# A change to a kernel

A Trainium2 kernel in Tile. Each change is traced through the code before it is run; then its result is given, and at the end why.

## The inputs

From the reference program:

~~~python
kernel_name = 'mk_macaron_d2_jaxref_r8_5c5668'
~~~

The reference program's inputs, by name, type and shape:

~~~text
L0_attn_x: float32 [4, 512, 128]
L0_attn_W_q: float32 [1024, 128]
L0_attn_W_k: float32 [1024, 128]
L0_attn_W_v: float32 [1024, 128]
L0_attn_W_o: float32 [128, 1024]
L0_ffn_Wg: float32 [128, 8]
L0_ffn_bg: float32 [8]
L0_ffn_W1: float32 [8, 128, 512]
L0_ffn_b1: float32 [8, 512]
L0_ffn_W2: float32 [8, 512, 128]
L0_ffn_b2: float32 [8, 128]
L1_attn_W_Q: float32 [128, 128]
L1_attn_W_K: float32 [128, 128]
L1_attn_W_V: float32 [128, 128]
L1_attn_W_K_prime: float32 [128, 128]
L1_attn_W_O: float32 [128, 128]
L1_attn_alpha: float32 []
L1_ffn_Wqkv: float32 [6, 128, 3072]
L1_ffn_q_scale: float32 [6, 64]
L1_ffn_k_scale: float32 [6, 64]
L1_ffn_Wo: float32 [6, 1024, 128]
L1_ffn_ln_g: float32 [6, 128]
L1_ffn_ln_b: float32 [6, 128]
L1_ffn_W1: float32 [6, 128, 682]
L1_ffn_b1: float32 [6, 682]
L1_ffn_W2: float32 [6, 341, 128]
L1_ffn_b2: float32 [6, 128]
~~~

## The kernel

This version passes the check below.

~~~python
import math
from functools import partial
from contextlib import ExitStack, contextmanager
import numpy as np
import concourse.bass as bass
import concourse.tile as tile
from concourse import mybir
F32 = mybir.dt.float32
FR = mybir.dt.float32r
BF16 = mybir.dt.bfloat16
AF = mybir.ActivationFunctionType
ALU = mybir.AluOpType
AX = mybir.AxisListType
NB, T, D = 4, 512, 128
DEPTH, HEADS, DH, WIN = 6, 16, 64, 32
NPAIR = HEADS // 2
NBLK = T // 128
E0, H0 = 8, 512
NEG = -1.0e30
LA = 3
def f32(ap):
    return ap.bitcast(F32)
class Net:
    def __init__(self, ctx, tc, t):
        self.tc, self.nc, self.t = tc, tc.nc, t
        en = ctx.enter_context
        self.cp = en(tc.tile_pool(name="cp", bufs=1))
        self.sb = self.ps = None
        self.dr = en(tc.tile_pool(name="dr", bufs=3, space=bass.MemoryType.DRAM))
        self.n = 0
        self.wd, self.saved = [], {}
        self.consts()
    @contextmanager
    def phase(self, name, px, lnset=True):
        self.px, self.lnset = px, lnset
        with self.tc.tile_pool(name=f"sb{name}", bufs=2) as sb, self.tc.tile_pool(
            name=f"ps{name}", bufs=1, space=bass.MemoryType.PSUM
        ) as ps:
            self.sb, self.ps = sb, ps
            yield
    def uid(self, s):
        self.n += 1
        return f"{s}{self.n}"
    def S(self, tag, shape, dt=F32, bufs=None):
        return self.sb.tile(shape, dt, tag=tag, name=self.uid(tag), bufs=bufs)
    def P(self, tag, bufs, shape=(128, 512)):
        return self.ps.tile(list(shape), F32, tag=tag, name=self.uid(tag), bufs=bufs)
    def PX(self, shape=(128, 512)):
        return self.P(*self.px, shape)
    def C(self, name, shape, dt=F32):
        return self.cp.tile(shape, dt, tag=name, name=name)
    def consts(self):
        nc, t = self.nc, self.t
        self.ident = self.C("ident", [128, 128])
        nc.sync.dma_start(self.ident, t["c_ident"])
        self.identb = self.C("identb", [128, 128], BF16)
        nc.vector.tensor_copy(self.identb, self.ident)
        cen = self.C("cen0", [128, 128])
        nc.sync.dma_start(cen, t["c_center"])
        self.cen = self.C("cen", [128, 128], FR)
        nc.vector.tensor_copy(self.cen, cen)
        self.ones = self.C("ones", [128, 128])
        nc.vector.memset(self.ones, 1.0 / 128.0)
        self.eps = self.C("eps", [128, 1])
        nc.vector.memset(self.eps, 1e-5)
        self.lnb = self.C("lnb", [128, 1])
        nc.vector.memset(self.lnb, 15.0 * math.log(2.0))
        self.mask = self.C("mask", [128, 2, 64], BF16)
        m32 = self.C("mask32", [128, 2, 64])
        nc.sync.dma_start(m32, t["c_mask"])
        nc.vector.tensor_copy(self.mask, m32)
        self.rope = self.C("rope", [128, NBLK, 8, 32])
        nc.sync.dma_start(self.rope, t["c_rope"])
        self.X = [self.C(f"x{b}", [128, T + 1]) for b in range(NB)]
        for b in range(NB):
            nc.vector.memset(self.X[b][:, 0:1], 0.0)
    def mm3(self, out, lh, ll, rh, rl, start=True, stop=True):
        mm = self.nc.tensor.matmul
        mm(out, lhsT=lh, rhs=rh, start=start, stop=False)
        mm(out, lhsT=lh, rhs=rl, start=False, stop=False)
        mm(out, lhsT=ll, rhs=rh, start=False, stop=stop)
    def split_shifted(self, b, tag, bufs=None):
        nc, x = self.nc, self.X[b]
        hi = self.S(tag + "h", [128, T], FR, bufs)
        lo = self.S(tag + "l", [128, T], FR, bufs)
        for r, o in ((slice(0, 64), 1), (slice(64, 128), 0)):
            nc.vector.tensor_copy(hi[r], x[r, o : o + T])
            nc.gpsimd.tensor_tensor(lo[r], x[r, o : o + T], f32(hi[r]), ALU.subtract)
        return hi, lo
    def split_plain(self, b, tag):
        nc, x = self.nc, self.X[b]
        hi = self.S(tag + "h", [128, T], FR, 1)
        lo = self.S(tag + "l", [128, T], FR, 1)
        nc.vector.tensor_copy(hi, x[:, 1 : T + 1])
        nc.gpsimd.tensor_tensor(lo, x[:, 1 : T + 1], f32(hi), ALU.subtract)
        return hi, lo
    def norm_from_split(self, hi, lo, g=None, bias=None, tag="xn"):
        nc = self.nc
        xc = self.PX()
        nc.tensor.matmul(xc, lhsT=self.cen, rhs=hi, start=True, stop=False)
        nc.tensor.matmul(xc, lhsT=self.cen, rhs=lo, start=False, stop=True)
        sq = self.S("ft", [128, T], bufs=3)
        qi = nc.scalar.activation(sq, xc, AF.Square)
        if self.lnset:
            with self.tc.issue_after(qi.ins):
                nc.scalar.preload_act_table_set("natural_log_exp_and_others")
        vp = self.PX()
        nc.tensor.matmul(vp, lhsT=self.ones, rhs=sq, start=True, stop=True)
        lnv = self.S("ft", [128, T], bufs=3)
        nc.scalar.activation(lnv, vp, AF.Ln, bias=self.eps)
        nc.scalar.activation(lnv, lnv, AF.Exp, scale=-0.5)
        xn = self.S("ft", [128, T], bufs=3)
        nc.vector.tensor_tensor(xn, xc, lnv, ALU.mult)
        if g is not None:
            nc.vector.tensor_scalar(xn, xn, g, bias, ALU.mult, ALU.add)
        return xn
    def split(self, src, tag, bufs=None):
        nc = self.nc
        hi = self.S(tag + "h", [128, T], FR, bufs)
        lo = self.S(tag + "l", [128, T], FR, bufs)
        nc.vector.tensor_copy(hi, src)
        nc.gpsimd.tensor_tensor(lo, src, f32(hi), ALU.subtract)
        return hi, lo
    def lt_prepare(self, l):
        nc, t = self.nc, self.t
        self.wd.append([self.dr.tile([128, 2, 512], F32, tag=f"wd{l}_{c}", name=f"wd{l}_{c}", bufs=1) for c in range(8)]
                       + [self.dr.tile([128, 2, 1152], F32, tag=f"wf{l}", name=f"wf{l}", bufs=1)])
        def plain(src, dst, n):
            raw = self.S("wraw", [128, 512])
            nc.sync.dma_start(raw[:, 0:n], src)
            wt = self.S("wprep", [128, 2, 512], FR)
            nc.scalar.copy(wt[:, 0, 0:n], raw[:, 0:n])
            nc.gpsimd.tensor_tensor(wt[:, 1, 0:n], raw[:, 0:n], f32(wt[:, 0, 0:n]), ALU.subtract)
            nc.sync.dma_start(dst, f32(wt[:, :, 0:n]))
        def fused(half):
            vo = self.S("wvo", [128, 4, 2, 128], bufs=1)
            nc.sync.dma_start(vo, t["wvo"][l, :, 4 * half : 4 * half + 4])
            for e in range(2):
                p = self.PX()
                r = slice(64 * e, 64 * e + 64)
                for j in range(4):
                    nc.tensor.matmul(p[:, 128 * j : 128 * j + 128], lhsT=vo[r, j, 0, :], rhs=vo[r, j, 1, :], start=True, stop=True)
                wt = self.S("wprep", [128, 2, 512], FR)
                nc.scalar.copy(wt[:, 0, :], p)
                nc.vector.tensor_tensor(wt[:, 1, :], p, f32(wt[:, 0, :]), ALU.subtract)
                nc.sync.dma_start(self.wd[l][4 + 2 * half + e], f32(wt))
        tasks = [partial(plain, t["wqk"][l, :, c * 512 : (c + 1) * 512], self.wd[l][c], 512) for c in range(4)]
        tasks += [partial(fused, half) for half in range(2)]
        tasks += [partial(plain, t["wffn"][l, :, 384 * c : 384 * c + 384], self.wd[l][8][:, :, 384 * c : 384 * c + 384], 384) for c in range(3)]
        return tasks
    def load512(self, l, c):
        wt = self.S("w512", [128, 2, 512], FR, bufs=10)
        self.nc.sync.dma_start(f32(wt), self.wd[l][c])
        return wt
    def lt_small(self, w, l):
        nc, t = self.nc, self.t
        col = self.S("wcol", [128, 9])
        nc.sync.dma_start(col, t["wcol"][l])
        w["col"] = col
        sc = self.S("wsc", [128, 8, 32], bufs=1)
        nc.sync.dma_start(sc, t["wsc"][l : l + 1].to_broadcast([128, 8, 32]))
        w["sc"] = sc
    def lt_table(self, w):
        tab = self.S("wtab", [128, NBLK, 8, 32], bufs=1)
        self.nc.gpsimd.tensor_tensor(tab, self.rope, w["sc"].unsqueeze(1).to_broadcast([128, NBLK, 8, 32]), ALU.mult)
        w["tab"] = tab
    def lt_ffn_weights(self, w, l):
        wf = self.S("wf", [128, 2, 1152], FR, bufs=1)
        self.nc.sync.dma_start(f32(wf), self.wd[l][8])
        w["ffn"] = wf
    def proj(self, w, b, i, hl):
        nc = self.nc
        hi, lo = hl
        cs = slice(128 * i, 128 * i + 128)
        hat = []
        ss = self.S("ss", [128, 2, 16])
        for z in range(2):
            h = self.S(f"hat{z}", [128, 16, 64], bufs=3)
            r = self.S("rot", [128, 16, 64], bufs=2)
            sq = self.S("sq", [128, 2, 16, 32], bufs=2)
            for half in range(2):
                p = self.PX()
                wt = w["qk"][2 * z + half]
                self.mm3(p, hi[:, cs], lo[:, cs], wt[:, 0, :], wt[:, 1, :])
                p3 = p.rearrange("p (h i) -> p h i", h=16)
                nc.scalar.activation(sq[:, half], p3, AF.Square)
                own = slice(32 * half, 32 * half + 32)
                oth = slice(32 - 32 * half, 64 - 32 * half)
                tb = lambda kk: w["tab"][:, i, 4 * z + kk : 4 * z + kk + 1, :].to_broadcast([128, 16, 32])
                nc.vector.tensor_tensor(h[:, :, own], p3, tb(2 * half), ALU.mult)
                nc.vector.tensor_tensor(r[:, :, oth], p3, tb(2 * half + 1), ALU.mult)
            nc.vector.tensor_reduce(ss[:, z, :], sq.rearrange("p a h i -> p h a i"), AX.XY, ALU.add)
            nc.gpsimd.tensor_tensor(h, h, r, ALU.add)
            hat.append(h)
        ssc = self.S("ssc", [128, 32])
        nc.vector.tensor_scalar(ssc, ss.rearrange("p a h -> p (a h)"), 1e-24, None, ALU.max)
        y = self.S("rn", [128, 2, 16])
        y2 = y.rearrange("p a h -> p (a h)")
        nc.scalar.activation(y2, ssc, AF.Ln, scale=float(2.0**30))
        nc.scalar.activation(y2, y2, AF.Exp, scale=-0.5, bias=self.lnb)
        u = self.S("rnu", [128, 32])
        nc.vector.tensor_tensor(u, y2, y2, ALU.mult)
        nc.vector.tensor_tensor(u, u, ssc, ALU.mult)
        nc.vector.tensor_scalar(u, u, -0.5, 1.5, ALU.mult, ALU.add)
        nc.vector.tensor_tensor(y2, y2, u, ALU.mult)
        for z in range(2):
            nc.gpsimd.tensor_tensor(hat[z], hat[z], y[:, z, :].unsqueeze(2).to_broadcast([128, 16, 64]), ALU.mult)
        return hat
    def vproj(self, w, i, hl):
        nc = self.nc
        hi, lo = hl
        cs = slice(128 * i, 128 * i + 128)
        base = self.vcur
        nxt = self.dr.tile([160, 2048], F32, tag="vd", name=self.uid("vd"))
        for c, wt in enumerate(w["vo"]):
            half, e = divmod(c, 2)
            p = self.PX()
            self.mm3(p, hi[:, cs], lo[:, cs], wt[:, 0, :], wt[:, 1, :])
            vs = self.S("vs", [128, 512], bufs=3)
            nc.scalar.copy(vs, p)
            c0 = 1024 * e + 512 * half
            nc.sync.dma_start(base[32:160, c0 : c0 + 512], vs)
            nc.sync.dma_start(nxt[0:32, c0 : c0 + 512], vs[96:128, :])
        V = [self.S("V", [128, 1024], bufs=6) for _ in range(4)]
        for wdw in range(4):
            src = base[32 * wdw : 32 * wdw + 64, :].rearrange("j (e n) -> e j n", e=2)
            nc.sync.dma_start(V[wdw], src)
        self.vcur = nxt
        return V
    def trans(self, hat, prev):
        nc = self.nc
        qT = self.S("qT", [128, 8, 128])
        kT = self.S("kT", [128, 8, 160], bufs=2)
        for z, dst in ((1, kT[:, :, 32:160]), (0, qT)):
            for g in range(2):
                p = self.P("t", 2, (128, 4, 128))
                for j in range(4):
                    pr = 4 * g + j
                    nc.tensor.transpose(p[:, j, :], hat[z][:, 2 * pr : 2 * pr + 2, :].rearrange("p h d -> p (h d)"), self.ident)
                nc.scalar.copy(dst[:, 4 * g : 4 * g + 4, :], p)
        if prev is not None:
            nc.gpsimd.tensor_scalar(kT[:, :, 0:32], prev[:, :, 128:160], 1.0, 0.0, ALU.mult, ALU.add)
        return qT, kT
    def scores(self, qT, kT, first):
        nc = self.nc
        Pm = self.S("Pm", [128, 8, 2, 64])
        sm = self.S("sm", [128, 8, 2])
        for e in range(2):
            s = self.P("s", 2, (128, 8, 64))
            m = 1 if first else 0
            nc.tensor.matmul(s, lhsT=self.identb, rhs=self.mask[:, m : m + 1, :].to_broadcast([128, 8, 64]), start=True, stop=True, skip_group_check=True)
            r = slice(64 * e, 64 * e + 64)
            for p in range(8):
                for w in range(4):
                    c0 = 32 if (first and w == 0) else 0
                    nc.tensor.matmul(
                        s[32 * w : 32 * w + 32, p, c0:64], lhsT=qT[r, p, 32 * w : 32 * w + 32],
                        rhs=kT[r, p, 32 * w + c0 : 32 * w + 64], start=False, stop=True,
                        tile_position=(64 * e, 32 * w), skip_group_check=True)
            mx = self.S("mx", [128, 8])
            nc.vector.tensor_reduce(mx, s, AX.X, ALU.max)
            nc.vector.tensor_tensor(Pm[:, :, e, :], s, mx.unsqueeze(2).to_broadcast([128, 8, 64]), ALU.subtract)
            nc.scalar.activation(Pm[:, :, e, :], Pm[:, :, e, :], AF.Exp, scale=8.0)
            nc.vector.tensor_reduce(sm[:, :, e], Pm[:, :, e, :], AX.X, ALU.add)
        nc.vector.reciprocal(sm, sm)
        nc.gpsimd.tensor_tensor(Pm, Pm, sm.unsqueeze(3).to_broadcast([128, 8, 2, 64]), ALU.mult)
        return Pm
    def attend(self, b, i, Pm, V):
        nc = self.nc
        PT = self.S("PT", [128, 8, 128])
        for g in range(2):
            p = self.P("t", 2, (128, 4, 128))
            for j in range(4):
                nc.tensor.transpose(p[:, j, :], Pm[:, 4 * g + j].rearrange("p e k -> p (e k)"), self.ident)
            nc.scalar.copy(PT[:, 4 * g : 4 * g + 4, :], p)
        o = self.P("o", 1, (128, 128))
        for p in range(8):
            for w in range(4):
                nc.tensor.matmul(
                    o[32 * w : 32 * w + 32, :], lhsT=PT[:, p, 32 * w : 32 * w + 32], rhs=V[w][:, 128 * p : 128 * p + 128],
                    start=(p == 0), stop=(p == 7), tile_position=(0, 32 * w), skip_group_check=True)
        ob = self.S("ob", [128, 128])
        nc.scalar.copy(ob, o)
        pt = self.P("t", 2, (128, 4, 128))
        nc.tensor.transpose(pt[:, 0, :], ob, self.ident)
        xs = self.X[b][:, 1 + 128 * i : 129 + 128 * i]
        nc.vector.tensor_tensor(xs, pt[:, 0, :], xs, ALU.add)
    def ffn_steps(self, w, b):
        nc = self.nc
        st = {}
        def norm():
            hi, lo = self.split_shifted(b, "xn", 1)
            xn = self.norm_from_split(hi, lo, w["col"][:, 6:7], w["col"][:, 7:8])
            st["x"] = self.split(xn, "xn", 1)
            st["h"] = []
        def inner():
            xh, xl = st["x"]
            for c in range(3):
                ps = []
                for k in (3 + c, c):
                    p = self.PX()
                    ws = slice(128 * k, 128 * k + 128)
                    self.mm3(p, w["ffn"][:, 0, ws], w["ffn"][:, 1, ws], xh, xl)
                    ps.append(p)
                gl = self.S("ft", [128, T], bufs=3)
                gi = nc.scalar.activation(gl, ps[0], AF.Gelu, bias=w["col"][:, 3 + c : 4 + c])
                pr = self.S("ft", [128, T], bufs=3)
                nc.vector.scalar_tensor_tensor(pr, ps[1], w["col"][:, c : c + 1], gl, ALU.add, ALU.mult)
                st["h"].append(self.split(pr, f"ph{c}", 1))
            with self.tc.issue_after(gi.ins):
                nc.scalar.preload_act_table_set("natural_log_exp_and_others")
        def outer():
            y = self.PX()
            for c in range(3):
                ws = slice(768 + 128 * c, 896 + 128 * c)
                h, l = st["h"][c]
                self.mm3(y, w["ffn"][:, 0, ws], w["ffn"][:, 1, ws], h, l, c == 0, c == 2)
            x = self.X[b][:, 1 : T + 1]
            nc.vector.scalar_tensor_tensor(x, y, w["col"][:, 8:9], x, ALU.add, ALU.add)
        return [norm, inner, outer]
    def local_transformer(self, depth=DEPTH):
        nc = self.nc
        self.vcur = self.dr.tile([160, 2048], F32, tag="vd", name=self.uid("vd"))
        z = self.S("vs", [128, 512], bufs=3)
        nc.vector.memset(z[0:32], 0.0)
        for c in range(4):
            nc.sync.dma_start(self.vcur[0:32, 512 * c : 512 * c + 512], z[0:32])
        seq = [(l, b, i) for l in range(depth) for b in range(NB) for i in range(NBLK)]
        W, hl, hats, Vs, qk, pm = {}, {}, {}, {}, {}, {}
        todo = []
        N = len(seq)
        nc.scalar.preload_act_table_set("natural_log_exp_and_others")
        last = (NB - 1, NBLK - 1)
        def load_qk(l, cs):
            if l < depth:
                w = W.setdefault(l, {"qk": [], "vo": []})
                w["qk"] += [self.load512(l, c) for c in cs]
        def load_vo(l):
            if l < depth:
                W[l]["vo"] = [self.load512(l, c) for c in range(4, 8)]
        load_qk(0, range(4))
        load_vo(0)
        self.lt_small(W[0], 0)
        for n in range(-LA, N):
            if n + LA < N:
                l, b, i = seq[n + LA]
                if i == 0:
                    hl[l, b] = self.split_shifted(b, "xs")
                if (b, i) == (0, 0):
                    self.lt_table(W[l])
                if (b, i) == (0, 3):
                    self.lt_ffn_weights(W[l], l)
                hats[n + LA] = self.proj(W[l], b, i, hl[l, b])
                if (b, i) == (3, 1):
                    load_qk(l + 1, range(2))
                    if l + 1 < depth:
                        self.lt_small(W[l + 1], l + 1)
                if (b, i) == last:
                    load_qk(l + 1, range(2, 4))
            if 0 <= n + 1 < N:
                l, b, i = seq[n + 1]
                qT, kT = self.trans(hats.pop(n + 1), qk[n][1] if i else None)
                qk[n + 1] = (qT, kT)
                qk.pop(n - 1, None)
                pm[n + 1] = self.scores(qT, kT, i == 0)
                Vs[n + 1] = self.vproj(W[l], i, hl[l, b])
                if (b, i) == last:
                    load_vo(l + 1)
            if n >= 0:
                l, b, i = seq[n]
                self.attend(b, i, pm.pop(n), Vs.pop(n))
                if todo:
                    todo.pop(0)()
                if i == NBLK - 1:
                    todo += self.ffn_steps(W[l], b)
        for s in todo:
            s()
    def normed(self, b, tag="xn"):
        hi, lo = self.split_plain(b, "sp")
        return self.norm_from_split(hi, lo, tag=tag)
    def enter_lt(self, b):
        nc = self.nc
        d = self.dr.tile([128, T], F32, tag=f"sv{b}", name=self.uid("sv"), bufs=1)
        x = self.X[b][:, 1 : T + 1]
        nc.sync.dma_start(d, x)
        xn = self.normed(b)
        nc.vector.tensor_copy(x, xn)
        self.saved[b] = d
    def leave_lt(self, out=None):
        nc = self.nc
        for b in range(NB):
            s = self.S("sv", [128, T])
            nc.sync.dma_start(s, self.saved[b])
            x = self.X[b][:, 1 : T + 1]
            nc.vector.scalar_tensor_tensor(x, x, 0.5, s, ALU.mult, ALU.add)
            if out is not None:
                nc.sync.dma_start(out[b], x)
    def moe_weights(self):
        nc, t = self.nc, self.t
        self.mw = []
        for e in range(E0):
            w = self.S("mw", [128, 2, 1024], FR, bufs=E0)
            for c in range(2):
                raw = self.S("wraw", [128, 512])
                nc.sync.dma_start(raw, t["moe_w"][e, :, 512 * c : 512 * c + 512])
                cs = slice(512 * c, 512 * c + 512)
                nc.vector.tensor_copy(w[:, 0, cs], raw)
                nc.gpsimd.tensor_tensor(w[:, 1, cs], raw, f32(w[:, 0, cs]), ALU.subtract)
            self.mw.append(w)
        self.mg = self.S("mg", [128, E0], bufs=1)
        nc.sync.dma_start(self.mg, t["moe_g"])
        self.mbg = self.S("mbg", [E0, 1], bufs=1)
        nc.sync.dma_start(self.mbg, t["moe_bg"])
        self.mb = self.S("mb", [128, E0, 5], bufs=1)
        nc.sync.dma_start(self.mb, t["moe_b"])
    def gate(self, b):
        nc = self.nc
        xn = self.normed(b)
        lg = self.PX()
        nc.tensor.matmul(lg[0:E0, :], lhsT=self.mg, rhs=xn, start=True, stop=True)
        pr = self.S("mpr", [E0, T], bufs=1)
        nc.scalar.activation(pr, lg[0:E0, :], AF.Sigmoid, bias=self.mbg)
        wt = self.S("mwt", [E0, T], bufs=1)
        nc.vector.scalar_tensor_tensor(wt, pr, 0.5, pr, ALU.is_gt, ALU.mult)
        wd = self.dr.tile([E0, T], F32, tag="mwd", name=self.uid("mwd"), bufs=2)
        nc.sync.dma_start(wd, wt)
        return wd, self.split(xn, "mx")
    def expert_in(self, e, wd, xs):
        nc = self.nc
        wb = self.S("mwb", [128, T], bufs=3)
        nc.sync.dma_start(wb, wd[e : e + 1, :].to_broadcast([128, T]))
        hs = []
        for c in range(4):
            p = self.P("x", 4)
            ws = slice(128 * c, 128 * c + 128)
            self.mm3(p, self.mw[e][:, 0, ws], self.mw[e][:, 1, ws], *xs)
            h = self.S("mh", [128, T])
            hh = self.S("mhh", [128, T], FR, bufs=9)
            hl = self.S("mhl", [128, T], FR, bufs=9)
            b1 = self.mb[:, e, c : c + 1]
            nc.scalar.activation(hh, p, AF.Relu, bias=b1)
            nc.vector.tensor_scalar(h, p, b1, 0.0, ALU.add, ALU.max)
            (nc.gpsimd if c % 2 else nc.vector).tensor_tensor(hl, h, f32(hh), ALU.subtract)
            hs.append((hh, hl))
        return hs, wb
    def expert_out(self, b, e, hs, wb, acc):
        nc = self.nc
        y = self.P("y", 2)
        for c in range(4):
            ws = slice(512 + 128 * c, 640 + 128 * c)
            self.mm3(y, self.mw[e][:, 0, ws], self.mw[e][:, 1, ws], *hs[c], c == 0, c == 3)
        b2 = self.mb[:, e, 4:5]
        if e == 0:
            nc.vector.scalar_tensor_tensor(acc, y, b2, wb, ALU.add, ALU.mult)
        else:
            tm = self.S("mt", [128, T])
            nc.vector.scalar_tensor_tensor(tm, y, b2, wb, ALU.add, ALU.mult)
            nc.gpsimd.tensor_tensor(acc, acc, tm, ALU.add)
        if e == E0 - 1:
            x = self.X[b][:, 1 : T + 1]
            nc.vector.scalar_tensor_tensor(x, acc, 0.5, x, ALU.mult, ALU.add)
    def lin_weights(self):
        nc, t = self.nc, self.t
        self.lw = {}
        for k in ("lin_q", "lin_k", "lin_v", "lin_o"):
            w = self.S(k, [128, 8, 128], bufs=1)
            nc.sync.dma_start(w, t[k])
            self.lw[k] = w
    def linear_steps(self, b):
        nc, w = self.nc, self.lw
        mm = nc.tensor.matmul
        st = {}
        def big():
            return self.S("lbig", [128, 8, 128])
        def start():
            st["xn"] = self.normed(b)
        def gram():
            xn = st["xn"]
            p = self.PX((128, 4, 128))
            for i in range(4):
                nc.tensor.transpose(p[:, i, :], xn[:, 128 * i : 128 * i + 128], self.ident)
            xt = self.S("lxt", [128, 4, 128], bufs=1)
            nc.scalar.copy(xt, p)
            g = self.PX((128, 128))
            for i in range(4):
                mm(g, lhsT=xt[:, i, :], rhs=xt[:, i, :], start=(i == 0), stop=(i == 3))
            st["g"] = self.S("lg", [128, 128])
            nc.vector.tensor_copy(st["g"], g)
        def values():
            t1 = st["t1"] = big()
            for c in range(2):
                p = self.PX((128, 4, 128))
                mm(p, lhsT=st["g"], rhs=w["lin_v"][:, 4 * c : 4 * c + 4, :], start=True, stop=True)
                nc.scalar.copy(t1[:, 4 * c : 4 * c + 4, :], p)
        def keys():
            kv = st["kv"] = big()
            for c in range(2):
                p = self.PX((128, 4, 128))
                for j in range(4):
                    mm(p[:, j, :], lhsT=st["t1"][:, 4 * c + j, :], rhs=w["lin_k"][:, 4 * c + j, :], start=True, stop=True)
                nc.vector.tensor_copy(kv[:, 4 * c : 4 * c + 4, :], p)
        def outs():
            us = st["u"] = big()
            for c in range(2):
                p = self.PX((128, 4, 128))
                for e in range(2):
                    r = slice(64 * e, 64 * e + 64)
                    for j in range(4):
                        mm(p[r, j, :], lhsT=st["kv"][r, 4 * c + j, 64 * e : 64 * e + 64], rhs=w["lin_o"][r, 4 * c + j, :],
                           start=True, stop=True, tile_position=(64 * e, 64 * e))
                nc.scalar.activation(us[:, 4 * c : 4 * c + 4, :], p, AF.Copy, scale=0.125)
        def queries():
            m = self.PX((128, 128))
            for j in range(8):
                mm(m, lhsT=w["lin_q"][:, j, :], rhs=st["u"][:, j, :], start=(j == 0), stop=(j == 7))
            st["m"] = self.S("lg", [128, 128])
            nc.vector.tensor_copy(st["m"], m)
        def finish():
            o = self.PX()
            mm(o, lhsT=st["m"], rhs=st["xn"], start=True, stop=True)
            x = self.X[b][:, 1 : T + 1]
            nc.vector.tensor_tensor(x, o, x, ALU.add)
        return [start, gram, values, keys, outs, queries, finish]
    def first_half(self):
        side = []
        for l in range(DEPTH):
            side += self.lt_prepare(l)
        gates = {}
        def gate(k):
            gates[k] = self.gate(k % NB)
        units = 2 * NB * E0
        at = {}
        for k in range(1, 2 * NB):
            at.setdefault(E0 * k - 4, []).append(partial(gate, k))
        for b in range(NB):
            for j, f in enumerate(self.linear_steps(b)):
                at.setdefault(E0 * (b + 1) + 2 + min(j, 5), []).append(f)
            if b < NB - 1:
                at.setdefault(E0 * (NB + b + 1) + 2, []).append(partial(self.enter_lt, b))
        gate(0)
        pend = None
        accs = {}
        for n in range(units):
            k, e = divmod(n, E0)
            if e == 0:
                accs[k] = self.S("macc", [128, T])
            cur = (k % NB, e, *self.expert_in(e, *gates[k]), accs[k])
            if pend:
                self.expert_out(*pend)
            pend = cur
            for f in at.get(n, []):
                f()
            if n > 1 and side:
                side.pop(0)()
        self.expert_out(*pend)
        for f in side:
            f()
        self.enter_lt(NB - 1)
    def two_weights(self):
        nc, t = self.nc, self.t
        self.tw = self.S("tw", [128, 5, 128], bufs=1)
        nc.sync.dma_start(self.tw, t["two_w"])
        al = self.S("tal", [128, 2], bufs=1)
        nc.sync.dma_start(al[:, 0:1], t["alpha"].to_broadcast([128, 1]))
        nc.vector.tensor_scalar(al[:, 1:2], al[:, 0:1], -1.0, 1.0, ALU.mult, ALU.add)
        self.tal = al
        f = self.S("tk", [12, T], bufs=1)
        nc.sync.dma_start(f, t["c_two"].rearrange("a b t -> (a b) t"))
        fb = self.S("tkb", [12, T], BF16, bufs=1)
        nc.vector.tensor_copy(fb, f)
        self.tsel = self.dr.tile([2, 6, T], BF16, tag="tsel", name="tsel", bufs=1)
        nc.sync.dma_start(self.tsel.rearrange("a b t -> (a b) t"), fb)
    def parts3(self, src, tag, rows):
        nc = self.nc
        out = []
        cur = src
        for k in range(3):
            p = self.S(f"{tag}{k}", [rows, T], BF16, bufs=1)
            nc.scalar.copy(p, cur)
            out.append(p)
            if k < 2:
                r = self.S(f"{tag}r{k}", [rows, T], bufs=1)
                nc.gpsimd.tensor_tensor(r, cur, p, ALU.subtract)
                cur = r
        return out
    def two_attention(self):
        nc, w = self.nc, self.tw
        mm = nc.tensor.matmul
        order = {"q": (0, 1, 0, 1, 0, 2), "k": (0, 0, 1, 1, 2, 0), "p": (0, 0, 1, 1, 2, 0)}
        for b in range(NB):
            xn = self.normed(b)
            st = {}
            for z, nme in enumerate(("q", "k", "p")):
                p = self.P("m", 1, (128, 2, T))
                mm(p[:, 0, :], lhsT=w[:, z, :], rhs=xn, start=True, stop=True)
                f = self.S("tf", [128, T])
                nc.scalar.activation(f, p[:, 0, :], AF.Copy, scale=(1.0 / math.sqrt(8.0) if nme == "q" else 1.0))
                dd = self.dr.tile([3, 128, T], BF16, tag="td", name=self.uid("td"), bufs=3)
                for k, a in enumerate(self.parts3(f, "tp", 128)):
                    nc.sync.dma_start(dd[k], a)
                s = self.S("ts" + nme, [128, 8, T], BF16)
                for e in range(2):
                    for k, v in enumerate(order[nme]):
                        nc.sync.dma_start(s[64 * e + 8 * k : 64 * e + 8 * k + 8],
                                          dd[v].rearrange("(p e d) t -> e d p t", e=2, d=8)[e])
                    if nme != "q":
                        nc.sync.dma_start(s[64 * e + 48 : 64 * e + 54],
                                          self.tsel[0 if nme == "k" else 1].unsqueeze(1).to_broadcast([6, 8, T]))
                st[nme] = s
            va = self.S("tva", [128, 4, HEADS, 32])
            nc.gpsimd.memset(va, 0.0)
            nc.gpsimd.memset(va[:, :, :, 8:9], 1.0)
            for i in range(4):
                p = self.P("m", 1, (128, 2, T))
                mm(p[:, 0, 0:128], lhsT=xn[:, 128 * i : 128 * i + 128], rhs=w[:, 3, :], start=True, stop=True)
                nc.scalar.copy(va[:, i, :, 0:8], p[:, 0, 0:128].rearrange("p (h d) -> p h d", h=HEADS))
            nm = self.S("tnm", [128, 4, 2, HEADS])
            for i in range(4):
                for h in range(HEADS):
                    p = self.P("m", 1, (128, 2, T))
                    r = slice(64 * (h % 2), 64 * (h % 2) + 48)
                    for z, nme in enumerate(("k", "p")):
                        mm(p[:, z, :], lhsT=st["q"][r, h // 2, 128 * i : 128 * i + 128], rhs=st[nme][r, h // 2, :], start=True, stop=True)
                    nc.vector.tensor_reduce(nm[:, i, :, h], p, AX.X, ALU.max, negate=True)
            nt = self.P("o", 2)
            for i in range(4):
                nc.tensor.transpose(nt[0:32, 128 * i : 128 * i + 128], nm[:, i].rearrange("p z h -> p (z h)"), self.ident)
            nf = self.S("tnf", [32, T])
            nc.scalar.copy(nf, nt[0:32, :])
            dn = self.dr.tile([3, 32, T], BF16, tag="tdn", name=self.uid("tdn"), bufs=2)
            for k, a in enumerate(self.parts3(nf, "tn", 32)):
                nc.sync.dma_start(dn[k], a)
            for e in range(2):
                for z in range(2):
                    r0 = 64 * e + 48 + 3 * z
                    nc.sync.dma_start(st["q"][r0 : r0 + 3], dn[:, 16 * z : 16 * z + 16, :].rearrange("k (p e) t -> e k p t", e=2)[e])
            res = self.S("tres", [128, 4, HEADS, 8])
            for z, nme in enumerate(("k", "p")):
                for g in range(4):
                    o = self.P("o", 2)
                    for kt in range(4):
                        for hh in range(2):
                            s = self.P("s", 2, (128, 2, T))
                            for j in range(2):
                                h = 4 * g + 2 * hh + j
                                r = slice(64 * j, 64 * j + 54)
                                mm(s[:, j, :], lhsT=st[nme][r, h // 2, 128 * kt : 128 * kt + 128], rhs=st["q"][r, h // 2, :], start=True, stop=True)
                            ex = self.S("tex", [128, 2, T], bufs=4)
                            nc.scalar.activation(ex, s, AF.Exp)
                            for j in range(2):
                                c = 2 * hh + j
                                mm(o[32 * c : 32 * c + 32, :], lhsT=va[:, kt, 4 * g + c, :], rhs=ex[:, j, :], start=(kt == 0), stop=(kt == 3),
                                   tile_position=(0, 32 * c), skip_group_check=True)
                    of = self.S("tof", [128, T])
                    nc.vector.tensor_copy(of, o)
                    pt = self.P("o", 2, (128, 4, 128))
                    for i in range(4):
                        nc.tensor.transpose(pt[:, i, :], of[:, 128 * i : 128 * i + 128], self.ident)
                    pv = pt.rearrange("p i (h c) -> p i h c", h=4)
                    rc = self.S("trc", [128, 4, 4])
                    nc.vector.reciprocal(rc, pv[:, :, :, 8])
                    nc.vector.tensor_scalar(rc, rc, self.tal[:, z : z + 1], None, ALU.mult)
                    rb = rc.unsqueeze(3).to_broadcast([128, 4, 4, 8])
                    dst = res[:, :, 4 * g : 4 * g + 4, :]
                    if z == 0:
                        nc.vector.tensor_tensor(dst, pv[:, :, :, 0:8], rb, ALU.mult)
                    else:
                        tm = self.S("ttm", [128, 4, 4, 8])
                        nc.vector.tensor_tensor(tm, pv[:, :, :, 0:8], rb, ALU.mult)
                        nc.gpsimd.tensor_tensor(dst, dst, tm, ALU.add)
            pt = self.P("o", 2, (128, 4, 128))
            for i in range(4):
                nc.tensor.transpose(pt[:, i, :], res[:, i].rearrange("p h d -> p (h d)"), self.ident)
            rt = self.S("trt", [128, T])
            nc.scalar.copy(rt, pt.rearrange("p i c -> p (i c)"))
            y = self.P("o", 2)
            mm(y, lhsT=w[:, 4, :], rhs=rt, start=True, stop=True)
            x = self.X[b][:, 1 : T + 1]
            nc.vector.tensor_tensor(x, y, x, ALU.add)
    def whole(self, out):
        nc = self.nc
        for b in range(NB):
            nc.sync.dma_start(self.X[b][:, 1 : T + 1], self.t["x"][b])
        with self.phase("a", ("z", 2)):
            self.moe_weights()
            self.lin_weights()
            self.first_half()
        for last in (False, True):
            if last:
                with self.phase("e", ("x", 3)):
                    for b in range(NB):
                        self.enter_lt(b)
            with self.phase("b", ("x", 3), False):
                self.local_transformer()
            with self.phase("l", ("x", 3)):
                self.leave_lt(out if last else None)
            if not last:
                with self.phase("c", ("o", 2)):
                    self.two_weights()
                    self.two_attention()
def const_arrays():
    half = np.arange(0, DH, 2, dtype=np.float32)
    inv = (np.float32(1.0) / np.float32(10000.0) ** (half / np.float32(DH))).astype(np.float32)
    tt = np.arange(T, dtype=np.float32)
    fr = (tt[:, None] * inv[None, :]).astype(np.float32)
    base = ((half + np.float32(0.4 * DH)) / np.float32(1.4 * DH)).astype(np.float32)
    power = ((tt - np.float32(T // 2)) / np.float32(WIN // 2)).astype(np.float32)
    sc = (base[None, :] ** power[:, None]).astype(np.float32)
    cos, sin = np.cos(fr).astype(np.float32), np.sin(fr).astype(np.float32)
    rope = np.zeros((T, 8, 32), np.float32)
    for z, s in ((0, sc), (1, (np.float32(1.0) / sc).astype(np.float32))):
        rope[:, 4 * z + 0] = cos * s
        rope[:, 4 * z + 1] = sin * s
        rope[:, 4 * z + 2] = cos * s
        rope[:, 4 * z + 3] = -(sin * s)
    rope = rope.reshape(NBLK, 128, 8, 32).transpose(1, 0, 2, 3)
    r = np.arange(128)[:, None] % 32
    k = np.arange(32)[None, :]
    mask = np.zeros((128, 2, 64), np.float32)
    mask[:, :, 0:32] = np.where(k >= r, 0.0, NEG)[:, None, :]
    mask[:, :, 32:64] = np.where(k <= r, 0.0, NEG)[:, None, :]
    mask[0:32, 1, 0:32] = NEG
    two = np.zeros((2, 6, T), np.float32)
    two[0, 0:3] = 1.0
    two[1, 3:6] = 1.0
    return {
        "c_ident": np.eye(128, dtype=np.float32),
        "c_center": (np.eye(128) - 1.0 / 128).astype(np.float32),
        "c_mask": mask,
        "c_rope": np.ascontiguousarray(rope),
        "c_two": two,
    }
def lay_out(inp):
    g = {k: np.asarray(v) for k, v in inp.items()}
    a = dict(const_arrays())
    a["x"] = np.ascontiguousarray(g["L0_attn_x"].reshape(NB, T, D).transpose(0, 2, 1))
    qkv = g["L1_ffn_Wqkv"].reshape(DEPTH, D, 3, HEADS, 2, 32)
    a["wqk"] = np.ascontiguousarray(qkv[:, :, 0:2].transpose(0, 1, 2, 4, 3, 5)).reshape(DEPTH, D, 2048)
    wv = qkv[:, :, 2].reshape(DEPTH, D, NPAIR, 128).transpose(0, 3, 2, 1)
    wo = g["L1_ffn_Wo"].reshape(DEPTH, NPAIR, 128, D).transpose(0, 2, 1, 3)
    a["wvo"] = np.ascontiguousarray(np.stack([wv, wo], axis=3))
    inner = g["L1_ffn_W2"].shape[1]
    w1 = np.zeros((DEPTH, D, 2, 384), np.float32)
    w1[..., :inner] = g["L1_ffn_W1"].reshape(DEPTH, D, 2, inner)
    w2 = np.zeros((DEPTH, 384, D), np.float32)
    w2[:, :inner] = g["L1_ffn_W2"]
    w2 = w2.reshape(DEPTH, 3, 128, D).transpose(0, 2, 1, 3).reshape(DEPTH, 128, 384)
    a["wffn"] = np.concatenate([w1.reshape(DEPTH, D, 768), w2], axis=2)
    b1 = np.zeros((DEPTH, 2, 384), np.float32)
    b1[..., :inner] = g["L1_ffn_b1"].reshape(DEPTH, 2, inner)
    b1 = b1.reshape(DEPTH, 6, 128).transpose(0, 2, 1)
    cols = np.stack([g["L1_ffn_ln_g"], g["L1_ffn_ln_b"], g["L1_ffn_b2"]], axis=2)
    a["wcol"] = np.ascontiguousarray(np.concatenate([b1, cols], axis=2))
    sc = np.zeros((DEPTH, 8, 32), np.float32)
    for z, nme in ((0, "L1_ffn_q_scale"), (1, "L1_ffn_k_scale")):
        s = g[nme].reshape(DEPTH, 2, 32)
        sc[:, 4 * z + 0] = s[:, 0]
        sc[:, 4 * z + 1] = s[:, 0]
        sc[:, 4 * z + 2] = s[:, 1]
        sc[:, 4 * z + 3] = s[:, 1]
    a["wsc"] = sc
    w1 = g["L0_ffn_W1"]
    w2 = g["L0_ffn_W2"].reshape(E0, 4, 128, D).transpose(0, 2, 1, 3).reshape(E0, 128, 512)
    a["moe_w"] = np.ascontiguousarray(np.concatenate([w1, w2], axis=2))
    a["moe_g"] = np.ascontiguousarray(g["L0_ffn_Wg"])
    a["moe_bg"] = np.ascontiguousarray(g["L0_ffn_bg"].reshape(E0, 1))
    b1 = g["L0_ffn_b1"].reshape(E0, 4, 128).transpose(2, 0, 1)
    b2 = g["L0_ffn_b2"].transpose(1, 0)[:, :, None]
    a["moe_b"] = np.ascontiguousarray(np.concatenate([b1, b2], axis=2))
    a["lin_v"] = np.ascontiguousarray(g["L0_attn_W_v"].T).reshape(D, 8, 128)
    a["lin_k"] = np.ascontiguousarray(g["L0_attn_W_k"].T).reshape(D, 8, 128)
    a["lin_q"] = np.ascontiguousarray(g["L0_attn_W_q"].reshape(8, 128, D).transpose(1, 0, 2))
    a["lin_o"] = np.ascontiguousarray(g["L0_attn_W_o"].T.reshape(8, 128, D).transpose(1, 0, 2))
    names = ("Q", "K", "K_prime", "V", "O")
    a["two_w"] = np.ascontiguousarray(np.stack([g["L1_attn_W_" + n].T for n in names], axis=1))
    a["alpha"] = np.ascontiguousarray(g["L1_attn_alpha"].reshape(1, 1))
    return a
def kernel(**inputs):
    import concourse.bacc as bacc
    from concourse.bass_utils import run_bass_kernel_spmd
    arrays = lay_out(inputs)
    nc = bacc.Bacc("TRN2", target_bir_lowering=False, num_devices=1)
    t = {k: nc.dram_tensor(k, v.shape, mybir.dt.from_np(v.dtype), kind="ExternalInput").ap() for k, v in arrays.items()}
    out = nc.dram_tensor("out", (NB, D, T), F32, kind="ExternalOutput").ap()
    with tile.TileContext(nc) as tc, ExitStack() as ctx:
        Net(ctx, tc, t).whole(out)
    r = run_bass_kernel_spmd(nc, [arrays], core_ids=[0])
    return np.ascontiguousarray(r.results[0]["out"].transpose(0, 2, 1))
~~~

## The check

Each version is built for the chip and then run in the instruction-level simulator with its race detector on. The run must end, and the outputs must be finite and agree with the reference within bounds. A version can fail by a data race, a semaphore race, a deadlock, NaN or inf, wrong values, a read of memory that it has not written, or a refusal by the build. The simulator fills memory that was never written with NaN and refuses most reads of bytes that still belong to an earlier tile. Tile gives a tile its slot at its first write; tiles of one tag take their slots in the order in which the code first writes them, while other ready work may be reordered; a deadlock over slots is found when the kernel is built.

## Change 1, to the kernel above

~~~diff
--- before.py
+++ after.py
@@ -583,48 +583,49 @@
                 nc.gpsimd.tensor_tensor(r, cur, p, ALU.subtract)
                 cur = r
         return out
-    def two_attention(self):
+    def two_prepare(self, b, st):
         nc, w = self.nc, self.tw
         mm = nc.tensor.matmul
         order = {"q": (0, 1, 0, 1, 0, 2), "k": (0, 0, 1, 1, 2, 0), "p": (0, 0, 1, 1, 2, 0)}
-        for b in range(NB):
-            xn = self.normed(b)
-            st = {}
-            for z, nme in enumerate(("q", "k", "p")):
-                p = self.P("m", 1, (128, 2, T))
-                mm(p[:, 0, :], lhsT=w[:, z, :], rhs=xn, start=True, stop=True)
-                f = self.S("tf", [128, T])
-                nc.scalar.activation(f, p[:, 0, :], AF.Copy, scale=(1.0 / math.sqrt(8.0) if nme == "q" else 1.0))
-                dd = self.dr.tile([3, 128, T], BF16, tag="td", name=self.uid("td"), bufs=3)
-                for k, a in enumerate(self.parts3(f, "tp", 128)):
-                    nc.sync.dma_start(dd[k], a)
-                s = self.S("ts" + nme, [128, 8, T], BF16)
-                for e in range(2):
-                    for k, v in enumerate(order[nme]):
-                        nc.sync.dma_start(s[64 * e + 8 * k : 64 * e + 8 * k + 8],
-                                          dd[v].rearrange("(p e d) t -> e d p t", e=2, d=8)[e])
-                    if nme != "q":
-                        nc.sync.dma_start(s[64 * e + 48 : 64 * e + 54],
-                                          self.tsel[0 if nme == "k" else 1].unsqueeze(1).to_broadcast([6, 8, T]))
-                st[nme] = s
+        def start():
+            st["xn"] = self.normed(b)
+        def operand(z, nme):
+            p = self.PX()
+            mm(p, lhsT=w[:, z, :], rhs=st["xn"], start=True, stop=True)
+            f = self.S("tf", [128, T])
+            nc.scalar.activation(f, p, AF.Copy, scale=(1.0 / math.sqrt(8.0) if nme == "q" else 1.0))
+            dd = self.dr.tile([3, 128, T], BF16, tag="td", name=self.uid("td"), bufs=3)
+            for k, a in enumerate(self.parts3(f, "tp", 128)):
+                nc.sync.dma_start(dd[k], a)
+            s = self.S("ts" + nme, [128, 8, T], BF16)
+            for e in range(2):
+                for k, v in enumerate(order[nme]):
+                    nc.sync.dma_start(s[64 * e + 8 * k : 64 * e + 8 * k + 8],
+                                      dd[v].rearrange("(p e d) t -> e d p t", e=2, d=8)[e])
+                if nme != "q":
+                    nc.sync.dma_start(s[64 * e + 48 : 64 * e + 54],
+                                      self.tsel[0 if nme == "k" else 1].unsqueeze(1).to_broadcast([6, 8, T]))
+            st[nme] = s
+        def values():
             va = self.S("tva", [128, 4, HEADS, 32])
             nc.gpsimd.memset(va, 0.0)
             nc.gpsimd.memset(va[:, :, :, 8:9], 1.0)
             for i in range(4):
-                p = self.P("m", 1, (128, 2, T))
-                mm(p[:, 0, 0:128], lhsT=xn[:, 128 * i : 128 * i + 128], rhs=w[:, 3, :], start=True, stop=True)
-                nc.scalar.copy(va[:, i, :, 0:8], p[:, 0, 0:128].rearrange("p (h d) -> p h d", h=HEADS))
-            nm = self.S("tnm", [128, 4, 2, HEADS])
+                p = self.PX()
+                mm(p[:, 0:128], lhsT=st["xn"][:, 128 * i : 128 * i + 128], rhs=w[:, 3, :], start=True, stop=True)
+                nc.scalar.copy(va[:, i, :, 0:8], p[:, 0:128].rearrange("p (h d) -> p h d", h=HEADS))
+            st["va"] = va
+            st["nm"] = self.S("tnm", [128, 4, 2, HEADS])
+        def maxima(i, h):
+            r = slice(64 * (h % 2), 64 * (h % 2) + 48)
+            for z, nme in enumerate(("k", "p")):
+                p = self.P("m", 2)
+                mm(p, lhsT=st["q"][r, h // 2, 128 * i : 128 * i + 128], rhs=st[nme][r, h // 2, :], start=True, stop=True)
+                nc.vector.tensor_reduce(st["nm"][:, i, z, h : h + 1], p, AX.X, ALU.max, negate=True)
+        def rows():
+            nt = self.PX()
             for i in range(4):
-                for h in range(HEADS):
-                    p = self.P("m", 1, (128, 2, T))
-                    r = slice(64 * (h % 2), 64 * (h % 2) + 48)
-                    for z, nme in enumerate(("k", "p")):
-                        mm(p[:, z, :], lhsT=st["q"][r, h // 2, 128 * i : 128 * i + 128], rhs=st[nme][r, h // 2, :], start=True, stop=True)
-                    nc.vector.tensor_reduce(nm[:, i, :, h], p, AX.X, ALU.max, negate=True)
-            nt = self.P("o", 2)
-            for i in range(4):
-                nc.tensor.transpose(nt[0:32, 128 * i : 128 * i + 128], nm[:, i].rearrange("p z h -> p (z h)"), self.ident)
+                nc.tensor.transpose(nt[0:32, 128 * i : 128 * i + 128], st["nm"][:, i].rearrange("p z h -> p (z h)"), self.ident)
             nf = self.S("tnf", [32, T])
             nc.scalar.copy(nf, nt[0:32, :])
             dn = self.dr.tile([3, 32, T], BF16, tag="tdn", name=self.uid("tdn"), bufs=2)
@@ -634,49 +635,100 @@
                 for z in range(2):
                     r0 = 64 * e + 48 + 3 * z
                     nc.sync.dma_start(st["q"][r0 : r0 + 3], dn[:, 16 * z : 16 * z + 16, :].rearrange("k (p e) t -> e k p t", e=2)[e])
-            res = self.S("tres", [128, 4, HEADS, 8])
-            for z, nme in enumerate(("k", "p")):
-                for g in range(4):
-                    o = self.P("o", 2)
-                    for kt in range(4):
-                        for hh in range(2):
-                            s = self.P("s", 2, (128, 2, T))
-                            for j in range(2):
-                                h = 4 * g + 2 * hh + j
-                                r = slice(64 * j, 64 * j + 54)
-                                mm(s[:, j, :], lhsT=st[nme][r, h // 2, 128 * kt : 128 * kt + 128], rhs=st["q"][r, h // 2, :], start=True, stop=True)
-                            ex = self.S("tex", [128, 2, T], bufs=4)
-                            nc.scalar.activation(ex, s, AF.Exp)
-                            for j in range(2):
-                                c = 2 * hh + j
-                                mm(o[32 * c : 32 * c + 32, :], lhsT=va[:, kt, 4 * g + c, :], rhs=ex[:, j, :], start=(kt == 0), stop=(kt == 3),
-                                   tile_position=(0, 32 * c), skip_group_check=True)
-                    of = self.S("tof", [128, T])
-                    nc.vector.tensor_copy(of, o)
-                    pt = self.P("o", 2, (128, 4, 128))
-                    for i in range(4):
-                        nc.tensor.transpose(pt[:, i, :], of[:, 128 * i : 128 * i + 128], self.ident)
-                    pv = pt.rearrange("p i (h c) -> p i h c", h=4)
-                    rc = self.S("trc", [128, 4, 4])
-                    nc.vector.reciprocal(rc, pv[:, :, :, 8])
-                    nc.vector.tensor_scalar(rc, rc, self.tal[:, z : z + 1], None, ALU.mult)
-                    rb = rc.unsqueeze(3).to_broadcast([128, 4, 4, 8])
-                    dst = res[:, :, 4 * g : 4 * g + 4, :]
-                    if z == 0:
-                        nc.vector.tensor_tensor(dst, pv[:, :, :, 0:8], rb, ALU.mult)
-                    else:
-                        tm = self.S("ttm", [128, 4, 4, 8])
-                        nc.vector.tensor_tensor(tm, pv[:, :, :, 0:8], rb, ALU.mult)
-                        nc.gpsimd.tensor_tensor(dst, dst, tm, ALU.add)
-            pt = self.P("o", 2, (128, 4, 128))
+        head = [start] + [partial(operand, z, n) for z, n in enumerate(("q", "k", "p"))] + [values]
+        return head, [partial(maxima, i, h) for h in range(HEADS) for i in range(4)], rows
+    def two_main(self, b, st):
+        nc, w = self.nc, self.tw
+        mm = nc.tensor.matmul
+        res = {}
+        def scores(z, g, kt):
+            nme = "kp"[z]
+            if kt == 0:
+                res["o", z, g] = self.P("o", 2)
+                if "r" not in res:
+                    res["r"] = self.S("tres", [128, 4, HEADS, 8])
+            for c in range(4):
+                s = self.P("s", 2)
+                h = 4 * g + c
+                r = slice(64 * (c % 2), 64 * (c % 2) + 54)
+                mm(s, lhsT=st[nme][r, h // 2, 128 * kt : 128 * kt + 128], rhs=st["q"][r, h // 2, :], start=True, stop=True)
+                ex = self.S("tex", [128, T], bufs=10)
+                nc.scalar.activation(ex, s, AF.Exp)
+                res[kt, c] = ex
+        def values(z, g, kt):
+            o = res["o", z, g]
+            for c in range(4):
+                mm(o[32 * c : 32 * c + 32, :], lhsT=st["va"][:, kt, 4 * g + c, :], rhs=res.pop((kt, c)), start=(kt == 0), stop=(kt == 3),
+                   tile_position=(0, 32 * c), skip_group_check=True)
+        def collect(z, g, o):
+            of = self.S("tof", [128, T])
+            nc.scalar.copy(of, o)
+            pt = self.PX((128, 4, 128))
             for i in range(4):
-                nc.tensor.transpose(pt[:, i, :], res[:, i].rearrange("p h d -> p (h d)"), self.ident)
+                nc.tensor.transpose(pt[:, i, :], of[:, 128 * i : 128 * i + 128], self.ident)
+            pv = pt.rearrange("p i (h c) -> p i h c", h=4)
+            rc = self.S("trc", [128, 4, 4])
+            nc.vector.reciprocal(rc, pv[:, :, :, 8])
+            nc.vector.tensor_scalar(rc, rc, self.tal[:, z : z + 1], None, ALU.mult)
+            rb = rc.unsqueeze(3).to_broadcast([128, 4, 4, 8])
+            dst = res["r"][:, :, 4 * g : 4 * g + 4, :]
+            if z == 0:
+                nc.vector.tensor_tensor(dst, pv[:, :, :, 0:8], rb, ALU.mult)
+            else:
+                tm = self.S("ttm", [128, 4, 4, 8])
+                nc.vector.tensor_tensor(tm, pv[:, :, :, 0:8], rb, ALU.mult)
+                nc.gpsimd.tensor_tensor(dst, dst, tm, ALU.add)
+        def finish():
+            pt = self.PX((128, 4, 128))
+            for i in range(4):
+                nc.tensor.transpose(pt[:, i, :], res["r"][:, i].rearrange("p h d -> p (h d)"), self.ident)
             rt = self.S("trt", [128, T])
             nc.scalar.copy(rt, pt.rearrange("p i c -> p (i c)"))
-            y = self.P("o", 2)
+            y = self.PX()
             mm(y, lhsT=w[:, 4, :], rhs=rt, start=True, stop=True)
             x = self.X[b][:, 1 : T + 1]
             nc.vector.tensor_tensor(x, y, x, ALU.add)
+        steps = []
+        late = None
+        for z in range(2):
+            for g in range(4):
+                for kt in range(4):
+                    steps.append(partial(scores, z, g, kt))
+                    if late:
+                        steps += late
+                        late = None
+                    late = [partial(values, z, g, kt)]
+                    if kt == 3:
+                        late.append(lambda z=z, g=g: collect(z, g, res["o", z, g]))
+        return steps, late + [finish]
+    def two_attention(self):
+        sts = [{} for _ in range(NB)]
+        head, mx, rows = self.two_prepare(0, sts[0])
+        for f in head + mx + [rows]:
+            f()
+        tail = []
+        for b in range(NB):
+            steps, end = self.two_main(b, sts[b])
+            side = []
+            if b + 1 < NB:
+                head, mx, rows = self.two_prepare(b + 1, sts[b + 1])
+                side = head + mx
+            n = len(steps)
+            done = 0
+            for j, f in enumerate(steps):
+                f()
+                if j == 3:
+                    for g in tail:
+                        g()
+                want = len(side) * (j + 1) // n
+                while done < want:
+                    side[done]()
+                    done += 1
+            tail = end
+            if b + 1 < NB:
+                rows()
+        for g in tail:
+            g()
     def whole(self, out):
         nc = self.nc
         for b in range(NB):
@@ -695,7 +747,7 @@
             with self.phase("l", ("x", 3)):
                 self.leave_lt(out if last else None)
             if not last:
-                with self.phase("c", ("o", 2)):
+                with self.phase("c", ("n", 2)):
                     self.two_weights()
                     self.two_attention()
 def const_arrays():
~~~

### Trace

1. Hunks, in order.
 - `two_attention` splits into `two_prepare` (`start`, `operand`, `values`, `maxima`, `rows`) and `two_main` (`scores`, `values`, `collect`, `finish`), with a new driver that interleaves them.
 - PSUM: `m` goes from one two-bank tile to two one-bank tiles, `s` from two two-bank tiles to two one-bank tiles. `o` keeps 2 for accumulators only. The other PSUM tiles move to `self.PX()`.
 - SBUF: `tex` goes from `[128, 2, T]` with 4 buffers to `[128, T]` with 10. The maxima write `st["nm"][:, i, z, h : h + 1]`. The copy into `of` moves from vector to scalar.
 - `whole`: phase c uses `("n", 2)` in place of `("o", 2)`.

2. Space. Phase c has n 2 + m 2 + o 2 + s 2, each 512 fp32 = one 2 KiB bank, so 8 banks. The Trainium skill's PSUM page gives 8 banks per partition, an exact fit. `tex` grows from 4 × 4 KiB to 10 × 2 KiB, +4 KiB. The large tags are `tsq/tsk/tsp` 48 KiB, `tva` 16 KiB, `tex` 20 KiB and about 52 KiB of small tiles, with under 20 KiB in `cp`. That is far from roughly 208 KiB.

3. Shapes of the maxima. `p` is `[128, 512]` and the reduction over `AX.X` gives `[128, 1]`, matching the `h : h + 1` slice. The loops cover h 0..15, i 0..3, z 0..1, so all 128 columns of `nm` are written before `rows` transposes `nm[:, i]`. Reads of `q`, `k`, `p` use 48 rows (0:48 or 64:112), which six groups of eight rows fill in `operand`. Every byte read has its writer.

4. The list of steps. Each of 32 `(z, g, kt)` trips appends a `scores`, then the previous trip's `late`. Thirty-one `values` and seven `collect` enter `steps`, so n = 32 + 31 + 7 = 70. The eighth `collect`, the last `values` and `finish` are `end`. First trips: j=0 scores(0,0,0); j=1 scores(0,0,1); j=2 values(0,0,0); j=3 scores(0,0,2). Around a group change: scores(0,1,0), values(0,0,3), collect(0,0), scores(0,1,1), values(0,1,0). No group loses a trip.

5. Can the key `(kt, c)` be overwritten before its pop? At a group change, scores(0,1,0) writes keys `(0, c)`, while values(0,0,0) already popped those at j=2. Keys `(3, c)` are popped right after. Across batches `res` is a fresh dictionary in each `two_main` call, and the old closures in `tail` keep the old one, including `res["r"]`. Names do not cross.

6. Side work. `side` has 5 + 64 = 69 entries. `want = 69 * (j + 1) // 70` is 0 at j=0, 1 at j=1 (`start`), 2 at j=2 (`operand` q), 3 at j=3 after the tail, 5 at j=5 (`values`), and 69 at j=69. So all maxima are issued before `rows()`, which fills rows 48:54 and 112:118 of the next `q` before that batch's `scores` reads 54 rows. Rows 48:54 of `k` and `p` come from `tsel` in `operand`. Rows 54:64 stay unwritten, and the slice `64 * (c % 2) + 54` excludes them.

7. Slots of long-lived tiles at b=1, preparing batch 2.
 - `tsq`, `tsk`, `tsp` have 2 slots. Batch 2 needs batch 0's, whose last readers are batch 0's `scores`, all traced earlier. The deferred tail does not read them.
 - `tva`: the tail of batch 0 reads `st["va"]` at j=3; batch 2's memset comes at j=5, after it.
 - `tres`: batch 1 takes the second slot, and batch 2's first write follows batch 1's tail.
 - `ft` has 3: `sq`, `lnv`, `xn`. `xn` lives from `start` to `values` in `two_prepare`, and no other `ft` tile is made until the next batch's `start`.

8. `tex`, the tightest tag. Steady state holds 4 for the pending `values` and 4 for the new `scores`, 8 of 10. At a batch boundary batch b's (1,3,3) holds 4 until the tail at j=3. Batch b+1's j=0 makes 8 and j=1 makes 12. The eleventh tile's first write comes before, in code, the tail that frees a slot. Is that a cycle? The tail's `values` needs exponentials already written, `va`, and an `o` tile first written at kt=0. It makes no tile, and needs neither the blocked `ex` nor an `s` bank. It is ready work and may be ordered ahead; its four reads free four slots, enough for tiles 11 and 12. The V tag of the local transformer has the same shape: `bufs=6`, four tiles made in `vproj` for n+1 before `attend` reads the four of n. The wait is finite.

9. `o` and `n` at that boundary. At j=2 batch b+1's first `values` takes one `o` slot while (1,3) of batch b holds the other; (1,2) was collected earlier. Two suffice. For `n`, code order is `xc`, `vp` (j=1), operand q (j=2), then the tail's `pt`, `pt`, `y`. `xc` and `vp` need only `X[b+1]` and free `ft` slots. Operand q's bank is released by its activation into `tf`, whose earlier users are finished work. Neither waits on the tail, so no loop closes.

10. PSUM rules. `scores` alternates row tiles at partitions 0 and 64. Could two write one bank at once? Each `s` is its own bank, and reuse waits for the `Exp` that reads it. The o groups open one per quadrant: `o[32 * c : 32 * c + 32, :]` with `start=(kt == 0)`. The Trainium skill's PSUM page says the clear is per bank and quadrant, so the four accumulations do not disturb each other, and interleaved matmuls go to other banks.

11. Engines and order. ScalarE may read `o` in PSUM and write SBUF. GpSimd ops touch only SBUF tiles: the memsets, `parts3`, the `dst` add and the `lo` subtraction. `start` for b+1 reads `X[b+1]` while `finish` writes `X[b]`, different tensors. Exp, Copy, Square and Ln are the functions used in this phase, and the norm's preload names the exp-and-ln set. Removed waits are generated again from tile accesses.

12. Weighing. The riskiest new access is the eleventh `tex` tile at a batch boundary, closed by `res.pop((kt, c))` in a tail that needs nothing blocked. The exact PSUM fit and slot reuse also close, and the arithmetic per element is unchanged. The forecast is a pass; the residual risk is the builder's slot handling at step 8.

Verdict before the run: it passes the check (chance of passing: 90 in 100).

### Result

The version passed the check.

## Why change 1 passed

A near version deadlocked:

~~~text
DeadlockException: Deadlock detected!
Tile sph7401_33441 (needed by I-33443, InstTensorCopy from kernel.py::94) is waiting for a slot of tag 'sph' of pool 'sbc' (bufs=1); all of that tag's slots are held by sph6936_32174.
Tile n6746_31611 (needed by I-31612, InstMatmult from kernel.py::108) is waiting for a slot of tag 'n' of pool 'psc' (bufs=1); all of that tag's slots are held by n6744_31605.
Tile tva7458_33622 (needed by I-33623, InstMemset from kernel.py::611) is waiting for a slot of tag 'tva' of pool 'sbc' (bufs=2); all of that tag's slots are held by tva6776_31715, tva6986_32328.
[cut]
~~~

From that version to this one:

~~~diff
--- before.py
+++ after.py
@@ -620,5 +620,5 @@
             r = slice(64 * (h % 2), 64 * (h % 2) + 48)
             for z, nme in enumerate(("k", "p")):
-                p = self.P("m", 3)
+                p = self.P("m", 2)
                 mm(p, lhsT=st["q"][r, h // 2, 128 * i : 128 * i + 128], rhs=st[nme][r, h // 2, :], start=True, stop=True)
                 nc.vector.tensor_reduce(st["nm"][:, i, z, h : h + 1], p, AX.X, ALU.max, negate=True)
@@ -645,5 +645,5 @@
             nme = "kp"[z]
             if kt == 0:
-                res["o"] = self.P("o", 2)
+                res["o", z, g] = self.P("o", 2)
                 if "r" not in res:
                     res["r"] = self.S("tres", [128, 4, HEADS, 8])
@@ -657,5 +657,5 @@
                 res[kt, c] = ex
         def values(z, g, kt):
-            o = res["o"]
+            o = res["o", z, g]
             for c in range(4):
                 mm(o[32 * c : 32 * c + 32, :], lhsT=st["va"][:, kt, 4 * g + c, :], rhs=res.pop((kt, c)), start=(kt == 0), stop=(kt == 3),
@@ -700,5 +700,5 @@
                     late = [partial(values, z, g, kt)]
                     if kt == 3:
-                        late.append(lambda z=z, g=g: collect(z, g, res["o"]))
+                        late.append(lambda z=z, g=g: collect(z, g, res["o", z, g]))
         return steps, late + [finish]
     def two_attention(self):
@@ -748,5 +748,5 @@
                 self.leave_lt(out if last else None)
             if not last:
-                with self.phase("c", ("n", 1)):
+                with self.phase("c", ("n", 2)):
                     self.two_weights()
                     self.two_attention()
~~~

The easiest place to break was the new tag `n`, which serves `norm_from_split` in this phase. There `xc = self.PX()` stays live until `nc.vector.tensor_tensor(xn, xc, lnv, ALU.mult)`, and `lnv` needs `vp = self.PX()`. Two slots must be held at once, and `self.phase("c", ("n", 2))` gives them. The banks add up: n 2, m 2, o 2, s 2 make the 8 that the Trainium skill's PSUM page allows.

The near version had `("n", 1)`, and m 3 kept its sum at 8. Its message says n6746, needed by the InstMatmult I-31612, waits for the only slot, held by n6744. Counting `uid` calls, n6744 is `xc`, 6745 is `sq` and n6746 is `vp`; after `lnv`, `xn` and three operands of nine names each comes tva6776, which the message prints. So batch 0's own norm is stuck: `vp` waits for `xc`, and the read that frees `xc` waits for `vp`. The waits on `sph` and `tva` belong to batch 2 and likely follow from it. The code and the message fit the rule: a slot is freed only after its tile's last access, which for `xc` is a read.

The former kernel ran these norms with `("o", 2)`. The near version gave no program, so nothing reached a chip.

The trace in hindsight. Steps 2 and 9 bear on the outcome: the 8-bank sum holds, and step 9 lists `xc` and `vp` against two `n` slots. It does not say that `xc` outlives `vp`, the very point on which one slot fails.

Step 9 is false in "need only `X[b+1]`": while main runs batch b+1, `side` prepares b+2, so the norm reads `X[b+2]`. Step 11 is false in "`start` for b+1 reads `X[b+1]` while `finish` writes `X[b]`": `start` beside that `finish` is the one for b+2. The tensors still differ.

Step 8 leaves out that `scores` at j=3 also precedes the tail, four more tiles; `values` at j=2 frees four. The pass settles its doubt over `tex`.

To carry over. When a helper's PSUM tiles move to a new tag, count how many of them one call keeps live together, here `xc` and `vp` in `norm_from_split`, and give the tag at least that many slots within the 8 banks.
